# A change to a kernel

A Trainium2 kernel in raw Bass. Each change is traced through the code before it is run; then its result is given, and at the end why.

## The inputs

From the reference program:

~~~python
kernel_name = 'mk_adaln_d1_jaxref_r8_8dd2cb'
~~~

The reference program's inputs, by name, type and shape:

~~~text
L0_attn_feature: float32 [32, 256, 128]
L0_attn_wq_w: float32 [128, 128]
L0_attn_wq_b: float32 [128]
L0_attn_w2_w: float32 [128]
L0_attn_w2_b: float32 [1]
L0_attn_ln_g: float32 [128]
L0_attn_ln_b: float32 [128]
L0_ffn_router_w: float32 [128, 8]
L0_ffn_router_b: float32 [8]
L0_ffn_W1: float32 [8, 128, 512]
L0_ffn_b1: float32 [8, 512]
L0_ffn_W2: float32 [8, 512, 128]
L0_ffn_b2: float32 [8, 128]
L0_c: float32 [32, 128]
L0_wmod: float32 [128, 768]
~~~

## The kernel

This version passes the check below. Parts that the changes do not touch are left out, as marked.

~~~python
from contextlib import ExitStack
import concourse.bass as bass
from concourse import mybir
F32 = mybir.dt.float32
I32 = mybir.dt.int32
U32 = mybir.dt.uint32
ALU = mybir.AluOpType
ACT = mybir.ActivationFunctionType
AX = mybir.AxisListType
B, T, D = 32, 256, 128
W = 64
TB = 16
NBLK = T // TB
NSLOT = W // TB
G, GB = 4, B // 4
E, F = 8, 512
FC = F // 128
TOK = B * TB
NTOK = B * T
NROWT = NBLK * G
NSCAN = NBLK - NSLOT
LN_EPS = 1e-5
NFIRST = B // 4
MASKED = -1e37
TAKEN = -3e38
Q32 = 32
BY_QUADRANT = [g * GB + b8 for b8 in range(GB) for g in range(G)]
BY_QUADRANT_KEYS = [(g * GB + b8, k) for b8 in range(GB) for k in range(2) for g in range(G)]
CHUNKS = ((0, 6, 56), (6, 4, 42), (10, 3, 32), (13, 3, 32))
TILE0 = [sum(c[2] for c in CHUNKS[:n]) for n in range(len(CHUNKS))]
NTILES = sum(c[2] for c in CHUNKS)
MAXB = max(c[1] for c in CHUNKS)
MAXR = G * MAXB
MAXT = max(c[2] for c in CHUNKS)
RING = 8
LEAD = 5
for _blk0, _nb, _nt in CHUNKS:
    assert _nt >= 2 * G * _nb + E - 1
SEGMENTS = ((0, 3, None, 0, None), (3, 7, 0, 14, None), (7, 10, 1, 14, 0), (10, 12, 2, 16, 1))
TAIL = ((3, 32, (10, 11, 12)),)
TICKS = 21
STEP0 = 2
NEXT_Q = STEP0 + 8
STREAMS = {}
# ... lines 45 to 61 left out
def ring_uses(k, q):
    return (k - q + RING - 1) // RING
OUT, HIDDEN, RELU, OUTPUT, DONE = 1, 2, 3, 4, 5
def packed(k):
    return min(k // 2, 8)
CHUNK_USES = {}
WORD0, PACK = {}, {}
NWORDS = _streams()
def adaln_block_kernel(nc, feature, wq_w, wq_b, w2_w, w2_b, ln_g, ln_b, router_w, router_b,
                       W1, b1, W2, b2, c, wmod, out):
    h2_dram = nc.dram_tensor("h2_dram", [NTOK, D], F32, kind="Internal").ap()
    y_dram = nc.dram_tensor("y_dram", [1 + 2 * NTOK + 128 * NTILES + RING, D], F32, kind="Internal").ap()
    with ExitStack() as ctx:
        def sb(name, shape, dtype=F32):
            return ctx.enter_context(nc.sbuf_tensor(name, shape, dtype))
        def sem(name):
            return ctx.enter_context(nc.semaphore(name))
        ps_h = ctx.enter_context(nc.psum_tensor("ps_h", [128, 2, 512], F32))
        ps_y = ctx.enter_context(nc.psum_tensor("ps_y", [128, 512], F32))
        ps_x = ctx.enter_context(nc.psum_tensor("ps_x", [128, 512], F32))
        ps_wide = ctx.enter_context(nc.psum_tensor("ps_wide", [128, 1024], F32))
        ps_scan = ctx.enter_context(nc.psum_tensor("ps_scan", [128, 512], F32))
        ps_epi = ctx.enter_context(nc.psum_tensor("ps_epi", [128, 512], F32))
        x_sb = sb("x_sb", [128, NBLK, G, D])
        h_T = sb("h_T", [128, NBLK, TOK])
        w1_sb = sb("w1_sb", [128, E, F + FC])
        w2_sb = sb("w2_sb", [128, E, FC, D])
        ring_rows = sb("ring_rows", [128, 2, GB, D])
        ring_T = sb("ring_T", [128, B, W])
        q_blk = sb("q_blk", [128, B, Q32])
        score = sb("score", [128, GB, W])
        coef = score[:, :, :].rearrange("p b k -> p (b k)").rearrange("p (l c) -> p l c", c=Q32)
        prob = score
        o_rows = sb("o_rows", [128, GB, D])
        s_T = sb("s_T", [128, GB, 2, Q32])
        r_pad = sb("r_pad", [128, TB + 1, Q32])
        cross = sb("cross", [128, TB + 1, Q32])
        prod = sb("prod", [128, TB + 1, TB])
        wgt = sb("wgt", [128, TB, TB])
        coef_bd = sb("coef_bd", [128, GB, G, Q32])
        own_g = sb("own_g", [128, G])
        v_rows = sb("v_rows", [128, GB, D])
        prob_T = sb("prob_T", [128, GB, 2, Q32])
        mask = sb("mask", [128, NSLOT, W])
        below = sb("below", [128, TB])
        diag = sb("diag", [128, TB])
        unit = sb("unit", [128, 2 * TB - 1])
        ident = sb("ident", [128, 128])
        small = sb("small", [128, 16 * TB])
        m_score, m_old, z_part, z_zero, m_rel = (small[:, 8 * k:8 * k + 8] for k in range(5))
        neg_max = small[:, 64:64 + TB]
        z_inv = small[:, 144:145]
        tmp_r = sb("tmp_r", [128, TB, GB])
        tmp_d = sb("tmp_d", [128, TB, GB])
        col = sb("col", [128, TB + 1])
        gate_T = sb("gate_T", [128, 512])
        y_T = sb("y_T", [128, 512])
        z_sb = sb("z_sb", [128, G, D])
        h2_row = sb("h2_row", [128, G, D])
        h2_T = y_T
        stats = sb("stats", [128, G, 6])
        idle = sb("idle", [128, 1])
        mv = sb("mv", [128, G, 2])
        eps_t = sb("eps_t", [128, NROWT])
        mhalf = sb("mhalf", [128, NROWT])
        rstd = sb("rstd", [128, G])
        nmean = sb("nmean", [128, G])
        nmr = sb("nmr", [128, G])
        minus1 = sb("minus1", [128, G])
# ... lines 131 to 150 left out
        tot_flat = prod[:, :, :].rearrange("p a b -> p (a b)")
        inc_flat = wgt[:, :, :].rearrange("p a b -> p (a b)")
        tiles_e = sb("tiles_e", [128, E])
        tiles_to = sb("tiles_to", [128, E])
# ... lines 155 to 184 left out
        w2_col = sb("w2_col", [128, 1])
        w2b_col = sb("w2b_col", [128, 1])
        mod_T = sb("mod_T", [128, 2, B])
        g_scale = sb("g_scale", [128, G, D])
# ... lines 189 to 245 left out
        s_zg = sem("s_zg")
        s_x1 = sem("s_x1")
        s_lg = sem("s_lg")
        s_rt = sem("s_rt")
        s_etop = sem("s_etop")
        s_q_ps = sem("s_q_ps")
        s_q = sem("s_q")
        s_s_ps = sem("s_s_ps")
        s_sm = sem("s_sm")
        s_cen = sem("s_cen")
        s_ez = sem("s_ez")
        s_p = sem("s_p")
        s_pT = sem("s_pT")
        s_o_ps = sem("s_o_ps")
        s_o = sem("s_o")
        s_r_ps = sem("s_r_ps")
        s_r = sem("s_r")
        s_cross = sem("s_cross")
        s_max = sem("s_max")
        s_e = sem("s_e")
        s_prod = sem("s_prod")
        s_sum = sem("s_sum")
        s_zsum = sem("s_zsum")
        s_col = sem("s_col")
        s_row = sem("s_row")
        s_coef_T = sem("s_coef_T")
        s_coef = sem("s_coef")
        s_v_ps = sem("s_v_ps")
        s_v = sem("s_v")
        s_vT_ps = sem("s_vT_ps")
        s_vT = sem("s_vT")
        s_ring = sem("s_ring")
        s_rows = sem("s_rows")
        s_h2a = sem("s_h2a")
        s_h2r = sem("s_h2r")
        s_h2st = sem("s_h2st")
        s_h2ps = sem("s_h2ps")
# ... lines 283 to 304 left out
        def wait_apart(eng, semaphore, value):
            value = value if isinstance(value, int) else eng.snap(value)
            eng.wait_ge(s_const, 1)
            eng.wait_ge(semaphore, value)
        def load_rows(eng, n):
            eng.dma_start(rows_in[n % 4], feature[4 * n:4 * (n + 1)].rearrange("b (h p) d -> p (b h) d", p=128)
                          ).then_inc(s_x2[n % 4], 16)
        def norm_banks(n):
            return (ps_x, ps_y) if n % 2 == 0 else (ps_scan, ps_epi)
        @block.sync
        def _(sp):
# ... lines 316 to 322 left out
            sp.dma_start(w2_col[:, :], w2_w.rearrange("(d a) -> d a", a=1)).then_inc(s_attn_w, 16)
            sp.dma_start(w2b_col[:, :], w2_b.rearrange("(d a) -> d a", a=1).to_broadcast([128, 1])
                         ).then_inc(s_attn_w, 16)
            sp.dma_start(lng_bc, ln_g.rearrange("(a d) -> a d", a=1).to_broadcast([128, D])).then_inc(s_attn_w, 16)
            sp.dma_start(lnb_bc, ln_b.rearrange("(a d) -> a d", a=1).to_broadcast([128, D])).then_inc(s_attn_w, 16)
            sp.dma_start(rw_sb[:, :], router_w).then_inc(s_router, 16)
            sp.dma_start(rb_sb[:, :], router_b.rearrange("(a e) -> a e", a=1).to_broadcast([128, E])
                         ).then_inc(s_router, 16)
            sp.dma_start(b2_sb[:, :, :], b2.rearrange("(a e) d -> a e d", a=1)).then_inc(s_router, 16)
            for b in range(B):
                g, b8 = b // GB, b % GB
                sp.dma_start(x_sb[TB * b8:TB * (b8 + 1), :, g, :],
                             feature[b].rearrange("(k t) d -> t k d", t=TB)).then_inc(s_x, 16)
# ... lines 336 to 341 left out
            def store_values(s):
                slot = s % NSLOT
                sp.wait_ge(s_v, 2 * s + 2)
                for g in range(G):
                    row = Q32 * g + TB * (slot % 2)
                    sp.dma_start(ring_rows[row:row + TB, slot // 2, :, :],
                                 v_rows[Q32 * g:Q32 * g + TB, :, :]).then_inc(s_ring, 16)
            def store_h2(blk):
                sp.wait_ge(s_h2r, blk + 1)
                sp.dma_start(h2_dram[TOK * blk:TOK * (blk + 1), :].rearrange("(g p) d -> p g d", p=128),
                             h2_row[:, :, :]).then_inc(s_h2st, 16)
            def load_results(blk):
# ... lines 354 to 358 left out
                if blk >= 2:
                    sp.wait_ge(s_out[b], 16 * G * (blk // 2))
                else:
                    sp.wait_ge(s_shift, 1)
                for k in range(2):
# ... lines 364 to 367 left out
            def store_result(blk):
                sp.wait_ge(s_res, blk + 1)
                for g in range(G):
                    sp.dma_start(out[GB * g:GB * (g + 1), TB * blk:TB * (blk + 1), :],
                                 yc[:, blk % 2, 0, g, :]).then_inc(s_out[blk % 2], 16)
            def rows_stored(blocks):
                sp.wait_ge(s_ring, 16 * G * blocks + ROWS0)
                sp.sem_inc(s_rows, 1)
# ... lines 376 to 378 left out
            for s0, s1, _, _, comb in SEGMENTS:
                for s in range(s0, s1):
                    first = None if comb is None else CHUNKS[comb][0] + 2 * (s - s0)
                    if first is not None:
                        load_results(first)
# ... lines 384 to 398 left out
            sp.wait_ge(s_ring, 16 * G * NSCAN + ROWS0)
            sp.wait_ge(s_h2st, 16 * NBLK + SEED)
            for b in range(2):
                sp.wait_ge(s_out[b], 16 * G * (NBLK // 2))
            for q in range(RING):
                sp.wait_ge(s_give[q], 16 * CHUNK_USES[len(CHUNKS) - 1][q] + 16)
        @block.gpsimd
        def _(pool):
            n = [0]
            def order(ins):
                ins.then_inc(s_pool, 1)
                n[0] += 1
                pool.wait_ge(s_pool, n[0])
            order(pool.memset(ident[:, :], 0.0))
            order(pool.affine_select(out=ident[:, :], in_=ident[:, :], compare_op=ALU.not_equal, fill=1.0,
                                     base=0, pattern=[[-1, 128]], channel_multiplier=1))
            pool.sem_inc(s_ident, 1)
            order(pool.memset(mask[:, :, :], 0.0))
            order(pool.memset(below[:, :], 1.0))
            order(pool.memset(diag[:, :], 0.0))
            order(pool.memset(unit[:, :], 0.0))
            order(pool.memset(q_blk[:, :, :], 0.0))
            order(pool.memset(r_pad[:, 0:TB, :], 0.0))
            order(pool.memset(r_pad[:, TB, :], 1.0))
            order(pool.memset(coef_bd[:, :, :, :], 0.0))
            order(pool.memset(own_g[:, :], 0.0))
            for g in range(G):
                order(pool.memset(own_g[Q32 * g:Q32 * g + TB, g:g + 1], 1.0))
            order(pool.memset(eps_t[:, :], LN_EPS))
            order(pool.memset(mhalf[:, :], -0.5))
            order(pool.memset(minus1[:, :], -1.0))
            for e in range(E):
                order(pool.memset(rank_w[:, e:e + 1], float(E - e)))
            for i in range(8):
                order(pool.memset(pow8[:, i:i + 1], float(8 ** i)))
            pool.wait_ge(s_pool, n[0])
            order(pool.memset(unit[:, TB - 1:TB], 1.0))
            for g in range(G):
                rows = slice(Q32 * g, Q32 * (g + 1))
                order(pool.affine_select(out=below[rows, :], in_=below[rows, :], compare_op=ALU.is_gt, fill=0.0,
                                         base=0, pattern=[[-1, TB]], channel_multiplier=1))
                order(pool.affine_select(out=diag[rows, :], in_=diag[rows, :], compare_op=ALU.not_equal, fill=1.0,
                                         base=0, pattern=[[-1, TB]], channel_multiplier=1))
# ... lines 442 to 458 left out
            pool.wait_ge(s_pool, n[0])
            pool.memset(small[:, :], 0.0).then_inc(s_const, 1)
            for k in range(NFIRST):
                tiles = slice(8 * k, 8 * (k + 1))
# ... lines 463 to 468 left out
                if k == 2:
                    pool.wait_ge(s_x, 16 * B)
                    pool.wait_ge(s_pro, PRO_GATES)
                for blk in range(3 * (k - 2), min(3 * (k - 1), NBLK)) if k >= 2 else ():
                    m = pool.tensor_tensor(x_sb[:, blk, :, :], x_sb[:, blk, :, :], g_shift, ALU.add)
            m.then_inc(s_shift, 1)
# ... lines 475 to 477 left out
            def rstd_of(n_th):
                pool.wait_ge(s_mvv, n_th * G)
                pool.tensor_tensor(rstd[:, :], mv[:, :, 1], eps_t[:, 0:G], ALU.add).then_inc(s_var, 1)
                pool.tensor_tensor(nmean[:, :], mv[:, :, 0], minus1[:, :], ALU.mult).then_inc(s_var, 1)
                pool.wait_ge(s_var, 3 * n_th - 1)
                pool.tensor_tensor(rstd[:, :], rstd[:, :], mhalf[:, 0:G], ALU.pow).then_inc(s_var, 1)
                pool.wait_ge(s_var, 3 * n_th)
                pool.tensor_tensor(nmr[:, :], nmean[:, :], rstd[:, :], ALU.mult).then_inc(s_rs, 1)
            taken_by = [None] * RING
            def gather(key, n):
                chunk, k, _, tile0, _ = STREAMS[key]
                blk0, nb, _ = CHUNKS[chunk]
                q = n % k % RING
                if taken_by[q] is not None:
                    pool.wait_ge(s_xTp, taken_by[q] + 1)
                taken_by[q] = tile0 + n
                pool.indirect_dma_start(xg[:, q, :], None, h2_dram[0:TOK * (blk0 + nb), :],
                                        bass.IndirectOffsetOnAxis(take_row[:, tile0 + n:tile0 + n + 1], 0)
                                        ).then_inc(s_xg[q], 16)
            def scatter(key, n):
                _, k, _, tile0, _ = STREAMS[key]
                q = n % k % RING
                pool.wait_ge(s_yo, tile0 + n + 1 + SEED2)
                pool.indirect_dma_start(y_dram, bass.IndirectOffsetOnAxis(give_row[:, tile0 + n:tile0 + n + 1], 0),
                                        y_out[:, q, :], None).then_inc(s_give[q], 16)
            def begin(key):
                pool.wait_ge(s_tabs, STREAMS[key][0] + 1)
                blk0, nb, _ = CHUNKS[STREAMS[key][0]]
                pool.wait_ge(s_h2st, 16 * (blk0 + nb) + SEED)
                for n in range(LEAD):
                    gather(key, n)
            def body(blk, key, it):
                k, times = STREAMS[key][1:3] if key else (0, 0)
                for t in range(TICKS if blk is not None else k + DONE + 1):
                    if blk is not None and t == 1:
                        rstd_of(2 * blk + 1)
                    if blk is not None and t == EPI_NORM - 1:
                        rstd_of(2 * blk + 2)
                    if t < k and it * k + t + LEAD < k * times:
                        gather(key, it * k + t + LEAD)
                    if 0 <= t - DONE < k:
                        scatter(key, it * k + t - DONE)
            for blk in range(NSLOT - 1):
                body(blk, None, 0)
            for n, (s0, s1, chunk, _, _) in enumerate(SEGMENTS):
                key = ("seg", n) if chunk is not None else None
                if key:
                    begin(key)
# ... lines 526 to 532 left out
        def _(act):
            load_rows(act, 1)
            load_rows(act, 3)
            act.wait_ge(s_cond, 48)
            act.activation(c_exp, c_sb, ACT.Exp, scale=-1.0).then_inc(s_cexp, 1)
            act.wait_ge(s_moded, 1)
            for n in range(NFIRST):
                act.wait_ge(s_xt1, n + 1)
                for i in range(8):
                    b, half = 4 * n + i // 2, i % 2
                    m = act.activation(h_T[:, 8 * half:8 * (half + 1), TB * b:TB * (b + 1)],
                                       norm_banks(n)[i // 4][:, 128 * (i % 4):128 * (i % 4 + 1)].rearrange(
                                           "p (k t) -> p k t", t=TB),
                                       ACT.Identity, scale=mod_T[:, 1, b:b + 1], bias=mod_T[:, 0, b:b + 1])
                m.then_inc(s_h, 1)
            act.wait_ge(s_const, 1)
# ... lines 549 to 551 left out
            def tanh_values(blk, slot, done):
                wait_apart(act, s_yT, blk + SEED)
                wait_apart(act, s_vT, done)
                act.activation(gate_T[:, :].rearrange("p (b t) -> p b t", t=TB),
                               ring_T[:, :, bass.ds(slot * TB, TB)], ACT.Tanh).then_inc(s_tanh, 1)
            def scale_attn(blk, groups):
                if 0 in groups:
                    act.wait_ge(s_rs, 2 * blk + 1)
                for g in groups:
                    act.activation(z_sb[:, g, :], ps_epi[:, D * g:D * (g + 1)], ACT.Identity,
                                   scale=rstd[:, g:g + 1], bias=nmr[:, g:g + 1]).then_inc(s_z, 1)
            def normalise(blk, g):
                if g == 0:
                    wait_apart(act, s_rs, 2 * blk + 2)
                act.activation(z_sb[:, g, :], x_sb[:, blk, g, :], ACT.Identity,
                               scale=rstd[:, g:g + 1], bias=nmr[:, g:g + 1]).then_inc(s_xn, 1)
            def h2_cols(blk):
                act.wait_ge(s_h2ps, blk + 1)
                act.activation(h2_T[:, :], ps_epi[:, :], ACT.Copy).then_inc(s_h2, 1)
            def top_exp(blk):
                act.wait_ge(s_rt, blk * N_RT + RT_DTOP)
                act.activation(etop, dtop, ACT.Exp).then_inc(s_etop, 1)
            def queries_out(s):
                act.wait_ge(s_q_ps, s + 1)
                act.activation(q_blk[:, :, 0:TB], ps_scan[:, :].rearrange("p (b t) -> p b t", t=TB), ACT.Identity,
                               scale=w2_col[:, 0:1], bias=wqb_w2[:, 0:1]).then_inc(s_q, 1)
            def window_exp(s):
                act.wait_ge(s_cen, s + 1)
                act.activation(prob[:, :, :], score[:, :, :], ACT.Exp).then_inc(s_p, 1)
            def zero_exp(s):
                act.activation(z_zero, m_old, ACT.Exp, scale=-1.0, bias=w2b_col[:, 0:1]).then_inc(s_ez, 1)
            def old_rows(s):
                act.wait_ge(s_o_ps, s + 1 + SEED)
                act.activation(o_rows[:, :, :], ps_wide[:, :].rearrange("p (b d) -> p b d", d=D),
                               ACT.Copy).then_inc(s_o, 1)
            def values_out(s, half):
                act.wait_ge(s_v_ps, 2 * s + 1 + half)
                if half == 0:
                    act.wait_ge(s_ring, 16 * G * s + ROWS0)
                act.activation(v_rows[:, 4 * half:4 * half + 4, :],
                               ps_wide[:, 512 * half:512 * (half + 1)].rearrange("p (b d) -> p b d", d=D),
                               ACT.Copy).then_inc(s_v, 1)
            def step_exp(s, j):
                act.wait_ge(s_max, s * TB + j + 1)
                act.activation(wgt[:, j, 0:j + 1], cross[:, 0:j + 1, j], ACT.Exp,
                               bias=neg_max[:, j:j + 1]).then_inc(s_e, 1)
            def tile_cols(n, i):
                act.wait_ge(s_xTp, n + i + 1)
                act.wait_ge(s_h1, n + i + 1)
                act.activation(x_T[:, i % 2, :], ps_x[:, 0:128], ACT.Copy).then_inc(s_xT, 1)
            def relu(n, i, f):
                if f == 0:
                    act.wait_ge(s_h1, n + i + 1 + SEED2)
                    act.wait_ge(s_y, n + i + 1)
                m = act.activation(hid[:, i % 2, f, :], ps_h[:, i % 2, 128 * f:128 * (f + 1)], ACT.Relu,
                                   bias=w1_cur[:, i % 3, F + f:F + f + 1])
                if f == FC - 1:
                    m.then_inc(s_hid, 1)
            def tile_out(n, i, used):
                act.wait_ge(s_y, n + i + 1 + SEED2)
                act.wait_ge(s_give[i % RING], 16 * used + 16)
                act.activation(y_out[:, i % RING, :], ps_y[:, 0:128], ACT.Copy).then_inc(s_yo, 1)
            def body(s, blk, done, scan, key, it, n):
                k = STREAMS[key][1] if key else 0
                for t in range(TICKS if blk is not None else k + DONE + 1):
                    if scan:
                        if STEP0 <= t < STEP0 + TB:
# ... lines 619 to 654 left out
            for n, (s0, s1, chunk, k, _) in enumerate(SEGMENTS):
                key = ("seg", n) if chunk is not None else None
                with act.Fori(s0, s1) as s:
                    tile = s * k + (STREAMS[key][3] - s0 * k) if key else 0
                    body(s, s + NSLOT - 1, 2 * s + 2 + SEED2, True, key, s - s0, tile)
            body(None, NBLK - 1, None, False, None, 0, 0)
            for n in range(len(TAIL)):
# ... lines 662 to 664 left out
        def _(pe):
# ... lines 666 to 671 left out
            for n, k in enumerate((0, 1)):
                m = pe.matmul(ps_scan[:, B * n:B * (n + 1)], wmod_sb[:, D * k:D * (k + 1)], c_T,
                              start=True, stop=True)
            m.then_inc(s_mod, 1)
            pe.wait_ge(s_ctrep, 1)
            for dst, k in ((ps_wide[:, 0:512], 2), (ps_wide[:, 512:1024], 5), (ps_h[:, 0, :], 4), (ps_h[:, 1, :], 3)):
                for g in range(G):
                    m = pe.matmul(dst[:, D * g:D * (g + 1)], c_rep[:, g, :],
                                  wmod_sb[:, D * k:D * (k + 1)], start=True, stop=True)
            m.then_inc(s_gprod, 1)
            def transpose_groups(dst, src, sem_done):
                for g in range(G):
                    m = pe.transpose(dst[:, 128 * g:128 * (g + 1)], src[:, 128 * g:128 * (g + 1)], ident[:, :])
                m.then_inc(sem_done, 1)
# ... lines 686 to 695 left out
            for half in range(2):
                if half:
                    pe.wait_ge(s_ring, 1)
                else:
                    pe.wait_ge(s_vT, SEED2)
                    pe.wait_ge(s_pro, PRO_GATES)
                for b in range(B):
                    g, b8 = b // GB, b % GB
                    m = pe.matmul(ps_wide[Q32 * g:Q32 * (g + 1), 128 * b8:128 * (b8 + 1)],
                                  ring_T[:, b, Q32 * half:Q32 * (half + 1)], ident[:, :], start=True, stop=True)
                m.then_inc(s_rows_ps, 1)
            def y_to_rows(blk):
                pe.wait_ge(s_yT, blk + 1 + SEED)
                transpose_groups(ps_epi, y_T, s_ytok)
            def h2_to_cols(blk):
                pe.wait_ge(s_h2r, blk + 1)
                for g in range(G):
                    m = pe.transpose(ps_epi[:, 128 * g:128 * (g + 1)], h2_row[:, g, :], ident[:, :])
                m.then_inc(s_h2ps, 1)
            def logits(blk):
                pe.wait_ge(s_h2, blk + 1)
                for g in range(G):
                    m = pe.matmul(ps_epi[:, E * g:E * (g + 1)], h2_T[:, 128 * g:128 * (g + 1)], rw_sb[:, :],
                                  start=True, stop=True)
                m.then_inc(s_lg, 1)
            def queries(s):
                pe.wait_ge(s_r, s * N_R + SEED)
                pe.matmul(ps_scan[:, :], wq_sb[:, :], h_T[:, (s + NSLOT) % NBLK, :], start=True,
                          stop=True).then_inc(s_q_ps, 1)
            def scores(s):
                pe.wait_ge(s_q, s + 1)
                wait_apart(pe, s_vT, 2 * s + SEED2)
                for b in BY_QUADRANT:
                    g, b8 = b // GB, b % GB
                    m = pe.matmul(ps_scan[Q32 * g:Q32 * (g + 1), W * b8:W * (b8 + 1)], q_blk[:, b, :],
                                  ring_T[:, b, :], start=True, stop=True)
                m.then_inc(s_s_ps, 1)
            def cross_scores(s):
                wait_apart(pe, s_pT, s + 1)
                for b, k in BY_QUADRANT_KEYS:
                        g, b8 = b // GB, b % GB
                        quad = slice(Q32 * g, Q32 * (g + 1))
                        m = pe.matmul(ps_scan[quad, TB * b8:TB * (b8 + 1)], s_T[quad, b8, k, :],
                                      prob_T[quad, b8, k, 0:TB], start=(k == 0), stop=(k == 1))
                m.then_inc(s_r_ps, 1)
            def weigh_old(s):
                wait_apart(pe, s_rows, s + 1)
                for b, k in BY_QUADRANT_KEYS:
                        g, b8 = b // GB, b % GB
                        quad = slice(Q32 * g, Q32 * (g + 1))
                        m = pe.matmul(ps_wide[quad, D * b8:D * (b8 + 1)], prob_T[quad, b8, k, :],
                                      ring_rows[quad, k, b8, :], start=(k == 0), stop=(k == 1))
                m.then_inc(s_o_ps, 1)
            def values_cols(s):
                for half in range(2):
                    wait_apart(pe, s_coef, 2 * s + 1 + half)
                    if half == 0:
                        pe.wait_ge(s_o, s + 1)
                    for b8 in range(4 * half, 4 * half + 4):
                        at = 512 * half + G * TB * (b8 % 4)
                        m = pe.matmul(ps_wide[:, at:at + G * TB], o_rows[:, b8, :],
                                      coef_bd[:, b8, :, 0:TB], start=True, stop=True)
                    m.then_inc(s_vT_ps, 1)
            def values_rows(s, half):
                for b8 in range(4 * half, 4 * half + 4):
                    m = pe.matmul(ps_wide[:, D * b8:D * (b8 + 1)], coef_bd[:, b8, :, :], o_rows[:, b8, :],
                                  start=True, stop=True)
                m.then_inc(s_v_ps, 1)
            def route(n):
# ... lines 765 to 768 left out
                pe.matmul(ps_epi[:, 256:256 + E * nr], ones[:, :], pick[:, 0:nr, :], start=True,
                          stop=True).then_inc(s_rank, 1)
                for m in range(2 * t0, 2 * (t0 + nr)):
                    q, c, r = m // 4, m // 2 % 2, m % 2
# ... lines 773 to 776 left out
            def tile_transpose(n, i, used):
                pe.wait_ge(s_xg[i % RING], 16 * used + 16)
                pe.wait_ge(s_xT, n + i + 1)
                pe.transpose(ps_x[:, 0:128], xg[:, i % RING, :], ident[:, :]).then_inc(s_xTp, 1)
            def tile_hidden(n, i):
                pe.wait_ge(s_xT, n + i + 1 + SEED)
                pe.wait_ge(s_w1c, n + i + 1)
                pe.wait_ge(s_hid, n + i + 1)
                for f in range(FC):
                    m = pe.matmul(ps_h[:, i % 2, 128 * f:128 * (f + 1)], w1_cur[:, i % 3, 128 * f:128 * (f + 1)],
                                  x_T[:, i % 2, :], start=True, stop=True)
                m.then_inc(s_h1, 1)
            def tile_output(n, i, e):
                pe.wait_ge(s_hid, n + i + 1 + SEED2)
                pe.wait_ge(s_yo, n + i + SEED2)
                for f in range(FC):
                    pe.matmul(ps_y[:, 0:128], hid[:, i % 2, f, :], w2_sb[:, e, f, :], start=(f == 0), stop=False)
                pe.matmul(ps_y[:, 0:128], ones[0:1, :], b2_sb[0:1, e, :], start=False, stop=True).then_inc(s_y, 1)
            pe.wait_ge(s_attn_w, 16 * 6)
            pe.wait_ge(s_router, 16 * 3)
# ... lines 797 to 849 left out
        def _(dve):
            n = [0]
            def order(ins):
                ins.then_inc(s_pro, 1)
                n[0] += 1
                dve.wait_ge(s_pro, n[0])
# ... lines 856 to 881 left out
            def first_stats(k):
                dve.wait_ge(s_x2[k % 4], 16 * (k // 4 + 1))
                for i in range(8):
                    m = dve.bn_stats(st_all[:, 8 * k + i, :], rows_in[k % 4][:, i, :])
                m.then_inc(s_st1, 1)
                dve.wait_ge(s_st1, k + 1)
                for i in range(8):
                    m = dve.bn_aggr(mv_all[:, 8 * k + i, :], st_all[:, 8 * k + i, :])
                m.then_inc(s_mv1, 1)
            def first_scale(k):
                dve.wait_ge(s_rstd1, 2 * k + 2)
                for i in range(8):
                    n_th = 8 * k + i
                    m = dve.tensor_scalar(rows_in[k % 4][:, i, :], rows_in[k % 4][:, i, :], mv_all[:, n_th, 0:1],
                                          rstd_all[:, n_th:n_th + 1], ALU.subtract, ALU.mult)
                m.then_inc(s_xn1, 1)
            first_stats(0)
            first_stats(1)
            def clip(dst, src):
                order(dve.tensor_copy(ga_sb, src))
                order(dve.scalar_tensor_tensor(ga_abs, ga_sb, -1.0, ga_sb, ALU.mult, ALU.max))
                order(dve.tensor_scalar(ga_abs, ga_abs, 0.25, None, ALU.max))
                order(dve.tensor_scalar(ga_sgn, ga_sb, 0.0, 2.0, ALU.is_ge, ALU.mult))
                order(dve.scalar_tensor_tensor(dst, ga_sgn, -1.0, ga_abs, ALU.add, ALU.mult))
# ... lines 906 to 933 left out
            def gate_h(blk):
                dve.wait_ge(s_tanh, blk + 1)
                dve.scalar_tensor_tensor(y_T[:, :], gate_T[:, :], 1.0, h_T[:, blk, :], ALU.add,
                                         ALU.mult).then_inc(s_yT, 1)
            def norm_stats(src, n_th):
                for g in range(G):
                    m = dve.bn_stats(stats[:, g, :], src(g))
                m.then_inc(s_st, 1)
                dve.wait_ge(s_st, n_th)
                dve.tensor_copy(idle[:, :], stats[:, G - 1, 0:1])
                for g in range(G):
                    dve.bn_aggr(mv[:, g, :], stats[:, g, :]).then_inc(s_mvv, 1)
            def stats_attn(blk):
                dve.wait_ge(s_ytok, blk + 1)
                norm_stats(lambda g: ps_epi[:, D * g:D * (g + 1)], blk + 1)
# ... lines 949 to 978 left out
            def over_e(v):
                return v.unsqueeze(2).to_broadcast([128, G, E])
            def over_g(v):
                return v.unsqueeze(1).to_broadcast([128, G, E])
            def route_a(blk):
                k = [0]
                def step(ins):
                    ins.then_inc(s_rt, 1)
                    k[0] += 1
                    dve.wait_ge(s_rt, blk * N_RT + k[0])
# ... lines 989 to 1006 left out
                def step(ins, last=False):
                    ins.then_inc(s_rt, 1)
                    k[0] += 1
                    if not last:
                        dve.wait_ge(s_rt, blk * N_RT + k[0])
# ... lines 1012 to 1018 left out
            def route(n):
# ... lines 1020 to 1024 left out
                def step(ins):
                    ins.then_inc(s_route, 1)
                    n_route[0] += 1
                    dve.wait_ge(s_route, n_route[0])
# ... lines 1029 to 1037 left out
                count = pick[:, 0:nr, :].rearrange("p r e -> p (r e)").rearrange("p (e k) -> p e k", e=E)
                step(dve.tensor_tensor(count, inc[:, :, nr - 1:nr].to_broadcast([128, E, nr]),
                                       tile_lim[:, 0:nr].unsqueeze(1).to_broadcast([128, E, nr]), ALU.is_gt))
                step(dve.tensor_reduce(tiles_e[:, :], count, AX.X, ALU.add))
                step(dve.tensor_tensor_scan(tiles_to[:, :], ones[:, 0:E], tiles_e[:, :], 0.0, ALU.mult, ALU.add))
                step(dve.tensor_tensor(base_e[:, :], tiles_to[:, :], tiles_e[:, :], ALU.subtract))
                step(dve.tensor_tensor(inc, inc, tot, ALU.subtract))
                step(dve.scalar_tensor_tensor(inc, base_e[:, :].unsqueeze(2).to_broadcast([128, E, nr]),
                                              128.0, inc, ALU.mult, ALU.add))
                step(dve.tensor_tensor(pick[:, 0:nr, :], rank, inc.rearrange("p e r -> p r e"), ALU.add))
                for k, hot in enumerate((hot1, hot2)):
                    step(dve.tensor_tensor(scratch[k], pick[:, 0:nr, :], hot[:, rows, :], ALU.mult))
                    step(dve.tensor_reduce(slot_f[:, k, 0:nr], scratch[k], AX.X, ALU.add))
                step(dve.tensor_copy(slot_i[:, :, 0:nr], slot_f[:, :, 0:nr]))
                step(dve.tensor_scalar(part_i[:, 0, :, 0:nr], slot_i[:, :, 0:nr], 127, None, ALU.bitwise_and))
# ... lines 1053 to 1056 left out
                for q in range(t0 // 2, (t0 + nr) // 2):
                    two, h = slice(2 * q, 2 * q + 2), q % 2
                    if q >= 2:
                        dve.wait_ge(s_tab, 4 * (q - 1))
                    dve.tensor_tensor(oh_lo[h], iota_q[:, :].unsqueeze(1).unsqueeze(1).to_broadcast([128, 2, 2, 128]),
                                      lo_f[:, :, two].unsqueeze(3).to_broadcast([128, 2, 2, 128]), ALU.is_equal)
                    dve.tensor_tensor(oh_hi[h][:, :, :, 0:nt],
                                      iota_q[:, 0:nt].unsqueeze(1).unsqueeze(1).to_broadcast([128, 2, 2, nt]),
                                      hi_f[:, :, two].unsqueeze(3).to_broadcast([128, 2, 2, nt]),
                                      ALU.is_equal).then_inc(s_hi, 1)
                    dve.wait_ge(s_hi, q + 1)
                    dve.tensor_tensor(oh_hi[h][:, :, :, 0:nt], oh_hi[h][:, :, :, 0:nt],
                                      token1[:, :, two].unsqueeze(3).to_broadcast([128, 2, 2, nt]),
                                      ALU.mult).then_inc(s_oh, 1)
                ends = z_flat[:, 0:nt * (E - 1)].rearrange("p (j e) -> p j e", e=E - 1)
                step(dve.tensor_tensor(ends, iota_q[:, 0:nt].unsqueeze(2).to_broadcast([128, nt, E - 1]),
                                       tiles_to[:, 0:E - 1].unsqueeze(1).to_broadcast([128, nt, E - 1]), ALU.is_ge))
                step(dve.tensor_reduce(exp_f[:, 0:nt], ends, AX.X, ALU.add))
                word0, m, words = PACK[n]
                in_words = exp_f[:, 0:nt].rearrange("p (w i) -> p w i", i=m)
                step(dve.tensor_tensor(in_words, in_words, pow8[:, 0:m].unsqueeze(1).to_broadcast([128, words, m]),
                                       ALU.mult))
                step(dve.tensor_reduce(word_f[:, 0:words], in_words, AX.X, ALU.add))
                step(dve.tensor_copy(experts[:, word0:word0 + words], word_f[:, 0:words]))
                dve.wait_ge(s_tab, 2 * (t0 + nr))
                number, less, second, empty, away = (tab[:, k, 0:nt] for k in range(5))
                step(dve.tensor_copy(number, ps_epi[:, 0:nt]))
                step(dve.tensor_scalar(less, number, -1.0, 0.0, ALU.add, ALU.max))
                step(dve.tensor_scalar(second, number, float(NTOK), -float(NTOK), ALU.is_gt, ALU.mult))
                step(dve.tensor_tensor(take_row[:, tiles], less, second, ALU.add))
# ... lines 1087 to 1092 left out
            def tile_weights(n, i, e):
                wait_apart(dve, s_hid, n + (i if i >= 3 else SEED2))
                dve.tensor_copy(w1_cur[:, i % 3, :], w1_sb[:, e, :]).then_inc(s_w1c, 1)
            def combine(i, blk, b, half):
# ... lines 1097 to 1107 left out
                elif i < 3 * G:
                    dve.tensor_tensor(y1, y1, g_ffn[:, g, :], ALU.mult).then_inc(s_cmb, 1)
                else:
                    m = dve.tensor_tensor(y1, y1, x_sb[:, blk, g, :], ALU.add)
                    m.then_inc(s_cmb if i < 4 * G - 1 else s_res, 1)
            def window_max(s):
                dve.wait_ge(s_s_ps, s + 1)
                dve.scalar_tensor_tensor(score[:, :, :], ps_scan[:, :].rearrange("p (b k) -> p b k", k=W),
                                         w2b_col[:, 0:1],
                                         mask[:, s % NSLOT, :].unsqueeze(1).to_broadcast([128, GB, W]),
                                         ALU.add, ALU.add).then_inc(s_sm, 1)
                dve.wait_ge(s_sm, s * N_SM + 1)
                dve.tensor_reduce(m_score, score[:, :, :], AX.X, ALU.max).then_inc(s_sm, 1)
                dve.wait_ge(s_sm, s * N_SM + 2)
                dve.tensor_scalar(m_old, m_score, w2b_col[:, 0:1], None, ALU.max).then_inc(s_sm, 1)
                dve.wait_ge(s_sm, s * N_SM + 3)
                dve.tensor_tensor(score[:, :, :], score[:, :, :], m_old.unsqueeze(2).to_broadcast([128, GB, W]),
                                  ALU.subtract).then_inc(s_cen, 1)
                dve.transpose(s_T[:, :, :, :].rearrange("p b k i -> p (b k) i"),
                              ps_scan[:, :].rearrange("p (n c) -> p n c", c=Q32))
            def window_sum(s):
                dve.wait_ge(s_p, s + SEED + 1)
                dve.wait_ge(s_o_ps, s + SEED)
                dve.transpose(prob_T[:, :, :, :].rearrange("p b k i -> p (b k) i"),
                              prob[:, :, :].rearrange("p b (k c) -> p (b k) c", c=Q32)).then_inc(s_pT, 1)
                dve.tensor_scalar(m_rel, m_old, w2b_col[:, 0:1], None, ALU.subtract).then_inc(s_sm, 1)
                dve.wait_ge(s_sm, s * N_SM + 4)
                dve.tensor_tensor(tmp_d[:, :, :], diag[:, :].unsqueeze(2).to_broadcast([128, TB, GB]),
                                  m_rel.unsqueeze(1).to_broadcast([128, TB, GB]), ALU.mult).then_inc(s_sm, 1)
                dve.tensor_reduce(z_part, prob[:, :, :], AX.X, ALU.add).then_inc(s_sm, 1)
                dve.wait_ge(s_sm, s * N_SM + 6)
                dve.wait_ge(s_ez, s + 1)
                dve.tensor_tensor(r_pad[:, TB, 0:GB], z_part, z_zero, ALU.add).then_inc(s_sm, 1)
            def build_system(s):
                dve.wait_ge(s_r_ps, s + 1)
                r_v = ps_scan[:, 0:GB * TB].rearrange("p (b j) -> p j b", j=TB)
                dve.tensor_tensor(tmp_r[:, :, :], r_v, below[:, :].unsqueeze(2).to_broadcast([128, TB, GB]),
                                  ALU.mult).then_inc(s_r, 1)
                dve.wait_ge(s_r, s * N_R + SEED + 1)
                dve.wait_ge(s_sm, (s + 1) * N_SM)
                dve.tensor_tensor(r_pad[:, 0:TB, 0:GB], tmp_r[:, :, :], tmp_d[:, :, :], ALU.add).then_inc(s_r, 1)
                dve.wait_ge(s_r, s * N_R + SEED + 2)
                dve.transpose(cross[:, :, :], r_pad[:, :, :]).then_inc(s_r, 1)
                dve.wait_ge(s_r, s * N_R + SEED + 3)
                dve.tensor_copy(cross[:, 0:TB, TB], cross[:, TB, 0:TB]).then_inc(s_cross, 1)
            def step_max(s, j):
                if j == 0:
                    dve.wait_ge(s_cross, s + 1)
                else:
                    dve.wait_ge(s_col, s * TB + j)
                dve.tensor_reduce(neg_max[:, j:j + 1], cross[:, 0:j + 1, j], AX.X, ALU.max,
                                  negate=True).then_inc(s_max, 1)
            def step_mix(s, j, place):
                dve.wait_ge(s_e, s * TB + j + 1)
                if j:
                    dve.wait_ge(s_row, s * TB + j)
                dve.scalar_tensor_tensor(prod[:, TB, 0:j + 1], wgt[:, j, 0:j + 1], 1.0, cross[:, 0:j + 1, TB],
                                         ALU.mult, ALU.mult, accum_out=col[:, TB:TB + 1]).then_inc(s_zsum, 1)
                dve.tensor_tensor(prod[:, 0:TB, 0:j + 1], cross[:, 0:j + 1, 0:TB].rearrange("p l i -> p i l"),
                                  wgt[:, j, 0:j + 1].unsqueeze(1).to_broadcast([128, TB, j + 1]),
                                  ALU.mult).then_inc(s_prod, 1)
                dve.wait_ge(s_zsum, s * TB + j + 1)
                dve.reciprocal(z_inv, col[:, TB:TB + 1]).then_inc(s_sum, 1)
                place(4 * j + 1)
                dve.wait_ge(s_prod, s * TB + j + 1)
                dve.tensor_reduce(col[:, 0:TB], prod[:, 0:TB, 0:j + 1], AX.X, ALU.add).then_inc(s_sum, 1)
                place(4 * j + 2)
                dve.wait_ge(s_sum, 2 * (s * TB + j + 1))
                dve.tensor_scalar(cross[:, j, 0:TB + 1], col[:, :], z_inv, None, ALU.mult).then_inc(s_col, 1)
                place(4 * j + 3)
            def step_row(s, j):
                dve.scalar_tensor_tensor(cross[:, 0:j + 1, j], wgt[:, j, 0:j + 1], z_inv,
                                         unit[:, TB - 1 - j:TB], ALU.mult, ALU.mult).then_inc(s_row, 1)
            def coefficients(s):
                dve.wait_ge(s_row, s * TB + TB)
                dve.transpose(coef[:, :, :], cross[:, 0:TB, :]).then_inc(s_coef_T, 1)
                dve.wait_ge(s_coef_T, s + 1)
                for half in range(2):
                    some = slice(4 * half, 4 * half + 4)
                    dve.tensor_tensor(coef_bd[:, some, :, 0:TB].rearrange("p b g l -> p g b l"),
                                      coef[:, :, some].rearrange("p l b -> p b l").unsqueeze(1).to_broadcast(
                                          [128, G, 4, TB]),
                                      own_g[:, :].unsqueeze(2).unsqueeze(3).to_broadcast([128, G, 4, TB]),
                                      ALU.mult).then_inc(s_coef, 1)
            def values_cols(s, half):
                wait_apart(dve, s_vT_ps, 2 * s + 1 + half)
                some = slice(4 * half, 4 * half + 4)
                dve.tensor_copy(ring_T[:, :, bass.ds((s % NSLOT) * TB, TB)].rearrange(
                                    "p (g b) t -> p g b t", g=G)[:, :, some, :],
                                ps_wide[:, 512 * half:512 * half + 4 * G * TB].rearrange(
                                    "p (b g t) -> p g b t", g=G, t=TB)
                                ).then_inc(s_vT, 1)
# ... lines 1200 to 1203 left out
            def body(s, blk, scan, key, it, n, comb, more=True):
                k = STREAMS[key][1] if key else 0
                m = packed(k)
                words = [dve.value_load(experts[0:1, bass.ds(it * (k // m) + WORD0[key] + w, 1)], min_val=0,
                                        max_val=8 ** m - 1) for w in range(k // m)] if k else []
                def place(p):
                    if blk is not None and p < 4 * TB:
                        epilogue(p, blk)
                    if p % 2 and p // 32 < len(comb):
                        combine(p % 32 // 2, *comb[p // 32])
                for t in range(TICKS if blk is not None else k + DONE):
                    j = t - STEP0
                    if scan and t == 1:
                        window_sum(s)
                    if blk is not None and t == 1:
                        stats_attn(blk)
                    if scan and t == 1:
                        build_system(s)
                    if scan and 0 <= j < TB:
                        step_max(s, j)
                        if j:
                            step_row(s, j - 1)
                        if 0 <= t - OUT < k:
                            i = t - OUT
                            tile_weights(n, i, words[i // m] // 8 ** (i % m) % 8)
                        place(4 * j)
                        step_mix(s, j, place)
                    elif j >= 0 and not scan:
                        for p in range(4):
                            place(4 * j + p)
                    if scan and j == TB:
                        dve.wait_ge(s_col, s * TB + TB)
                        step_row(s, TB - 1)
                        coefficients(s)
                    if blk is not None and j == TB:
                        route_a(blk)
                    if scan and j == TB:
                        values_cols(s, 0)
                        values_cols(s, 1)
                    if blk is not None and j == TB:
                        route_b(blk)
                        if more:
                            gate_h(blk + 1)
                    if scan and j == TB:
                        window_max(s + 1)
                    i = t - OUT
                    if 0 <= i < k and not (scan and 0 <= j < TB):
                        tile_weights(n, i, words[i // m] // 8 ** (i % m) % 8)
            gate_h(0)
            window_max(0)
            with dve.Fori(0, NSLOT - 1) as blk:
                body(None, blk, False, None, 0, 0, ())
            for n, (s0, s1, chunk, k, comb) in enumerate(SEGMENTS):
                key = ("seg", n) if chunk is not None else None
                with dve.Fori(s0, s1) as s:
                    tile = s * k + (STREAMS[key][3] - s0 * k) if key else 0
                    pair = ()
                    if comb is not None:
                        first = CHUNKS[comb][0]
                        assert first % 2 == 0
                        pair = [(s * 2 + (first - 2 * s0 + b), b, s + (first // 2 - s0)) for b in range(2)]
                    body(s, s + NSLOT - 1, True, key, s - s0, tile, pair)
                if n < len(CHUNKS) - 1:
                    route(n)
            body(None, NBLK - 1, False, None, 0, 0, (), more=False)
            route(len(CHUNKS) - 1)
            for n, (_, _, blocks) in enumerate(TAIL):
                key = ("tail", n)
                body(None, None, False, key, 0, STREAMS[key][3], [(blk, blk % 2, blk // 2) for blk in blocks])
            for blk in range(CHUNKS[-1][0], NBLK):
                for i in range(4 * G):
                    combine(i, blk, blk % 2, blk // 2)
SEED = 1
SEED2 = 2
ROWS0 = 2
PRO_SILU, PRO_CT, PRO_GATES = 3, 4, 19
RT_DTOP, N_RT = 13, 16
N_SM, N_R = 7, 3
EPI_NORM = STEP0 + 8
EPI_COLS = STEP0 + 14
EPI_LOGITS = STEP0 + 15
P_SCALE, P_RES, P_STATS, P_AGGR, P_MOD, P_SHIFT = 4, 8, 16, 24, 40, 48
_INS = ['L0_attn_feature', 'L0_attn_wq_w', 'L0_attn_wq_b', 'L0_attn_w2_w', 'L0_attn_w2_b', 'L0_attn_ln_g',
        'L0_attn_ln_b', 'L0_ffn_router_w', 'L0_ffn_router_b', 'L0_ffn_W1', 'L0_ffn_b1', 'L0_ffn_W2',
        'L0_ffn_b2', 'L0_c', 'L0_wmod']
_OUTS = [((32, 256, 128), 'float32')]
def kernel(**inputs):
    import numpy as _np
    import concourse.bacc as _bacc
    from concourse import mybir as _mybir
    from concourse.bass_utils import run_bass_kernel_spmd as _run
    nc = _bacc.Bacc("TRN2", target_bir_lowering=False, num_devices=1)
    arrays, args = {}, []
    for name in _INS:
        a = _np.ascontiguousarray(inputs[name])
        arrays[f"in_{name}_dram"] = a
        args.append(nc.dram_tensor(f"in_{name}_dram", a.shape, _mybir.dt.from_np(a.dtype), kind="ExternalInput").ap())
    for i, (shape, dtype) in enumerate(_OUTS):
        dt = _mybir.dt.from_np(_np.dtype(dtype))
        args.append(nc.dram_tensor(f"out_{i}_dram", shape, dt, kind="ExternalOutput").ap())
# ... lines 1304 to 1308 left out
~~~

## The check

Each version is built for the chip and then run in the instruction-level simulator with its race detector on. The run must end, and the outputs must be finite and agree with the reference within bounds. A version can fail by a data race, a semaphore race, a deadlock, NaN or inf, wrong values, a read of memory that it has not written, or a refusal by the build. The simulator fills memory that was never written with NaN and refuses most reads of bytes that still belong to an earlier tile.

## Change 1, to the kernel above

~~~diff
--- before.py
+++ after.py
@@ -94,8 +94,8 @@
         prob = score
         o_rows = sb("o_rows", [128, GB, D])
         s_T = sb("s_T", [128, GB, 2, Q32])
-        r_pad = sb("r_pad", [128, TB + 1, Q32])
-        cross = sb("cross", [128, TB + 1, Q32])
+        r_pad = sb("r_pad", [128, TB + 2, Q32])
+        cross = sb("cross", [128, TB + 2, Q32])
         prod = sb("prod", [128, TB + 1, TB])
         wgt = sb("wgt", [128, TB, TB])
         coef_bd = sb("coef_bd", [128, GB, G, Q32])
@@ -108,8 +108,8 @@
         unit = sb("unit", [128, 2 * TB - 1])
         ident = sb("ident", [128, 128])
         small = sb("small", [128, 16 * TB])
-        m_score, m_old, z_part, z_zero, m_rel = (small[:, 8 * k:8 * k + 8] for k in range(5))
-        neg_max = small[:, 64:64 + TB]
+        m_score, m_old, z_part, z_zero = (small[:, 8 * k:8 * k + 8] for k in range(4))
+        neg_max = cross[:, TB + 1, 0:TB]
         z_inv = small[:, 144:145]
         tmp_r = sb("tmp_r", [128, TB, GB])
         tmp_d = sb("tmp_d", [128, TB, GB])
@@ -261,7 +261,6 @@
         s_r_ps = sem("s_r_ps")
         s_r = sem("s_r")
         s_cross = sem("s_cross")
-        s_max = sem("s_max")
         s_e = sem("s_e")
         s_prod = sem("s_prod")
         s_sum = sem("s_sum")
@@ -414,12 +413,13 @@
                                      base=0, pattern=[[-1, 128]], channel_multiplier=1))
             pool.sem_inc(s_ident, 1)
             order(pool.memset(mask[:, :, :], 0.0))
-            order(pool.memset(below[:, :], 1.0))
+            order(pool.memset(below[:, :], -1.0))
             order(pool.memset(diag[:, :], 0.0))
             order(pool.memset(unit[:, :], 0.0))
             order(pool.memset(q_blk[:, :, :], 0.0))
             order(pool.memset(r_pad[:, 0:TB, :], 0.0))
             order(pool.memset(r_pad[:, TB, :], 1.0))
+            order(pool.memset(r_pad[:, TB + 1, :], 0.0))
             order(pool.memset(coef_bd[:, :, :, :], 0.0))
             order(pool.memset(own_g[:, :], 0.0))
             for g in range(G):
@@ -592,8 +592,11 @@
                                ps_wide[:, 512 * half:512 * (half + 1)].rearrange("p (b d) -> p b d", d=D),
                                ACT.Copy).then_inc(s_v, 1)
             def step_exp(s, j):
-                act.wait_ge(s_max, s * TB + j + 1)
-                act.activation(wgt[:, j, 0:j + 1], cross[:, 0:j + 1, j], ACT.Exp,
+                if j == 0:
+                    act.wait_ge(s_cross, s + 1)
+                else:
+                    act.wait_ge(s_col, s * N_COL + 2 * j)
+                act.activation(wgt[:, j, 0:j + 1], cross[:, 0:j + 1, j], ACT.Exp, scale=-1.0,
                                bias=neg_max[:, j:j + 1]).then_inc(s_e, 1)
             def tile_cols(n, i):
                 act.wait_ge(s_xTp, n + i + 1)
@@ -1130,10 +1133,12 @@
                 dve.wait_ge(s_o_ps, s + SEED)
                 dve.transpose(prob_T[:, :, :, :].rearrange("p b k i -> p (b k) i"),
                               prob[:, :, :].rearrange("p b (k c) -> p (b k) c", c=Q32)).then_inc(s_pT, 1)
-                dve.tensor_scalar(m_rel, m_old, w2b_col[:, 0:1], None, ALU.subtract).then_inc(s_sm, 1)
+                dve.tensor_scalar(r_pad[:, TB + 1, 0:GB], m_old, -1.0, w2b_col[:, 0:1], ALU.mult, ALU.add
+                                  ).then_inc(s_sm, 1)
                 dve.wait_ge(s_sm, s * N_SM + 4)
                 dve.tensor_tensor(tmp_d[:, :, :], diag[:, :].unsqueeze(2).to_broadcast([128, TB, GB]),
-                                  m_rel.unsqueeze(1).to_broadcast([128, TB, GB]), ALU.mult).then_inc(s_sm, 1)
+                                  r_pad[:, TB + 1, 0:GB].unsqueeze(1).to_broadcast([128, TB, GB]), ALU.mult
+                                  ).then_inc(s_sm, 1)
                 dve.tensor_reduce(z_part, prob[:, :, :], AX.X, ALU.add).then_inc(s_sm, 1)
                 dve.wait_ge(s_sm, s * N_SM + 6)
                 dve.wait_ge(s_ez, s + 1)
@@ -1150,13 +1155,6 @@
                 dve.transpose(cross[:, :, :], r_pad[:, :, :]).then_inc(s_r, 1)
                 dve.wait_ge(s_r, s * N_R + SEED + 3)
                 dve.tensor_copy(cross[:, 0:TB, TB], cross[:, TB, 0:TB]).then_inc(s_cross, 1)
-            def step_max(s, j):
-                if j == 0:
-                    dve.wait_ge(s_cross, s + 1)
-                else:
-                    dve.wait_ge(s_col, s * TB + j)
-                dve.tensor_reduce(neg_max[:, j:j + 1], cross[:, 0:j + 1, j], AX.X, ALU.max,
-                                  negate=True).then_inc(s_max, 1)
             def step_mix(s, j, place):
                 dve.wait_ge(s_e, s * TB + j + 1)
                 if j:
@@ -1174,6 +1172,9 @@
                 place(4 * j + 2)
                 dve.wait_ge(s_sum, 2 * (s * TB + j + 1))
                 dve.tensor_scalar(cross[:, j, 0:TB + 1], col[:, :], z_inv, None, ALU.mult).then_inc(s_col, 1)
+                if j + 1 < TB:
+                    dve.scalar_tensor_tensor(neg_max[:, j + 1:TB], col[:, j + 1:TB], z_inv, neg_max[:, j + 1:TB],
+                                             ALU.mult, ALU.min).then_inc(s_col, 1)
                 place(4 * j + 3)
             def step_row(s, j):
                 dve.scalar_tensor_tensor(cross[:, 0:j + 1, j], wgt[:, j, 0:j + 1], z_inv,
@@ -1220,7 +1221,6 @@
                     if scan and t == 1:
                         build_system(s)
                     if scan and 0 <= j < TB:
-                        step_max(s, j)
                         if j:
                             step_row(s, j - 1)
                         if 0 <= t - OUT < k:
@@ -1232,7 +1232,7 @@
                         for p in range(4):
                             place(4 * j + p)
                     if scan and j == TB:
-                        dve.wait_ge(s_col, s * TB + TB)
+                        dve.wait_ge(s_col, (s + 1) * N_COL)
                         step_row(s, TB - 1)
                         coefficients(s)
                     if blk is not None and j == TB:
@@ -1279,6 +1279,7 @@
 PRO_SILU, PRO_CT, PRO_GATES = 3, 4, 19
 RT_DTOP, N_RT = 13, 16
 N_SM, N_R = 7, 3
+N_COL = 2 * TB - 1
 EPI_NORM = STEP0 + 8
 EPI_COLS = STEP0 + 14
 EPI_LOGITS = STEP0 + 15
~~~

### Trace

1. Hunks in order.
- `r_pad` and `cross` grow from 17 to 18 rows of 32 fp32.
- `m_rel` is dropped; `neg_max` moves from `small[:, 64:80]` to `cross[:, 17, 0:16]`.
- Semaphore `s_max` is removed.
- `below` starts at -1.0; `r_pad` row 17 is memset to 0.
- `step_exp` waits on `s_cross` (j=0) or `s_col` (j>0) and uses `scale=-1.0`.
- `window_sum` writes `r_pad[:, 17, 0:8]` and reads it for `tmp_d`.
- `step_max` and its call are gone.
- `step_mix` gains a running-min update of `neg_max[:, j+1:16]` that increments `s_col`.
- The end-of-scan wait becomes `(s + 1) * N_COL`, with `N_COL = 31`.

2. Space. Each buffer grows by one row of 128 bytes, 256 bytes per partition together. The growth is small and the full total cannot be formed.

3. Signs. `affine_select(... is_gt, fill=0.0)` keeps `below` where partition > column, so it is now -1 strictly below the diagonal. `tmp_r` is thus -R. The new `tensor_scalar` gives `m_old * -1.0 + w2b`, the negative of the old m_rel, so `tmp_d` is negated too. `r_pad[:, 0:16, 0:8]` is the exact negative of before. Row 16 holds z_part + z_zero, which keeps its sign. The transpose works on 32x32 blocks, so `cross[b, l, i] = r_pad[i, l, b]`, and row 17 gives `neg_max[b, i] = -m_rel_i`.

4. Is the running min the old negated max? Column i was maximised over rows 0..i after rows 0..i-1 had been rewritten. Row i still held its diagonal, m_rel_i. The seed is the negated diagonal. Step j writes `cross[:, j, i] = col[i] * z_inv`, and the new instruction takes the min of that same product with `neg_max[i]` for i>j. For i=1: seed, then step 0. For i=7: seed and steps 0..6. For i=15: seed and steps 0..14. This matches, including the factors.

5. Does the negated matrix reach the coefficients? `step_row(j)` overwrites `cross[0:j+1, j]` with zeros and `wgt[j]*z_inv` on the last row, since `unit` is 1 at column 15 only. Those are positive, and later rows mix them with positive weights into columns below j. Negative scores sit only in columns not yet solved, and each is cleared when its turn comes. Column 16 holds z and stays positive. The final `cross[:, 0:TB, :]` has the old meaning.

6. Exponent. Before: exp(cross - max). Now: `-1.0 * cross' + neg_max`, the same number. Lanes b>=8 of each quadrant see `r_pad` row 17 columns 8..31, memset to 0, so neg_max is 0, each weight is 1 and the sum stays positive. No NaN arises there.

7. Who writes row 17 first? Pool's memset precedes the `s_const` increment, as the memsets of rows 0..16 do. The DVE writes columns 0:8 before `s_sm` step 4 and waits for it before `tmp_d`. `build_system` waits `(s+1)*7` before its add, then `s_r` +2 before the transpose, so the transpose sees row 17. Window counts are 3 in `window_max` and 4 in `window_sum`: 7, unchanged. Rewriting row 17 in scan s+1 follows the previous scan's `s_r` +3 wait. Closed.

8. `s_col` count. Steps 0..14 give 2 each and step 15 gives 1: 31 per scan. ACT at j=1 of scan 0 waits 2, at j=8 waits 16, at j=15 waits 30. In scan 1, j=1 waits 33. Each value needs both increments of the preceding step, from one FIFO engine. The end wait is 31, 62 and so on. At j=0, `s_cross` comes after the DVE waited for the transpose, so both the column and neg_max[0] are present. No cycle: DVE waits `s_e`, and ACT waits for the earlier DVE work only.

9. Hazards of the new min. It reads `col` and `z_inv` after `wait_ge(s_sum, 2 * (...))`. Its old `neg_max` came from the previous step's min. Step j first passes `s_e`, which ACT raises only after `s_col` reached 2j, so the earlier write has completed. Its range j+1..15 never includes neg_max[j], which ACT reads. The next step's writes to `col` also lie behind `s_e`.

10. Which waits left with `step_max`? It held the DVE on `s_cross` and `s_col`. Reads of `cross` in `step_mix(j)` are covered through `s_e`. `wgt` writes by ACT follow `s_cross` of the same scan, hence all older DVE reads, the route scratch `inc_flat` included. One access lost its direct wait: `step_row(j-1)` writes `cross[0:j, j-1]`, including element [j-1, j-1], shortly after `tensor_scalar` wrote row j-1.

11. Is that write-after-write ordered? For j=1 both write `cross[:, 0, 0]`; for j=8, `cross[:, 7, 7]`. Between them stand the new min and `place(4*j+3)`; no printed `s_col` wait does. Both run on VectorE, whose queue the Trainium skill's VectorE and PSUM pages describe as strict FIFO with a pipeline drain after each operation. Those pages warn that the drain does not make a read-after-write safe. `step_row` does not read `cross`; its inputs `wgt` and `z_inv` were already waited for. Stale-read measurements therefore do not apply to it, but the skill does not promise the write-after-write order outright. In-order streaming writes with a full instruction between them leave the later value standing. A detector strict about two writes of one engine could still object. At j=16 the wait of 31 covers the last case.

12. Does ACT's read of column j meet DVE's write of column j-1? They are different elements, and the earlier order allowed the same overlap after `s_max`. The final transpose waits `s_row`, behind the `s_col` wait. Closed.

13. Legality. The min is a `scalar_tensor_tensor` in SBUF with a [128,1] scalar, and its output coincides exactly with its second input. The `tensor_scalar` mixes one immediate and one pointer scalar, both fp32. All operands start at partition 0, and the transpose covers 18 blocks of 32 columns. `_streams`, `epilogue`, `combine` and the route interiors are partly left out; nothing printed shows another user of `m_rel`, `s_max` or the old neg_max columns.

14. Weighing. Algebra, counts and first writes all agree. The riskiest new access is `step_row(j-1)` rewriting the diagonal element without a direct `s_col` wait. It is supported by VectorE's FIFO order and the intervening min, while a data race report remains the main alternative. The forecast is a pass.

Verdict before the run: it passes the check (chance of passing: 62 in 100).

### Result

The version failed with a data race.

~~~text
RaceCondition: Single-core race (core 0)
WRITE(cross) without proper synchronization with prior op WRITE(cross) which is DVE instruction #406, but this WRITE is only synchronized with DVE instructions through #405.
Prior Instruction I-10295 : DVE TensorScalarPtr wait:S[s_sum]>=R[DVE_tmp_10292] out=[dt.float32@cross_set:[[576, 128], [1, 17]]] in=[dt.float32@col_set:[[17, 128], [1, 17]], dt.float32@small_set+144:[[256, 128], [1, 1]]] op0=AluOpType.mult reverse0=False op1=AluOpType.bypass reverse1=False apply_transpose=False is_tensor_scalar_addr=False is_scalar_tensor_tensor=False is_tensor_tensor_scan=False negate_second_output=False  update:S[s_col]++1
Current Instruction I-10297 : DVE TensorScalarPtr out=[dt.float32@cross_set:[[576, 128], [32, 1]]] in=[dt.float32@wgt_set:[[256, 128], [1, 1]], dt.float32@small_set+144:[[256, 128], [1, 1]], dt.float32@unit_set+15:[[31, 128], [1, 1]]] op0=AluOpType.mult reverse0=False op1=AluOpType.mult reverse1=False apply_transpose=False is_tensor_scalar_addr=False is_scalar_tensor_tensor=True is_tensor_tensor_scan=False negate_second_output=False  update:S[s_row]++1
~~~

## Trying a fix

Steps 10 and 11 found this pair: I-10295, DVE #406, is `tensor_scalar` writing row 0 of `cross`, and I-10297 is `step_row` writing `cross[:, 0, 0]`. Sync through #405 shows that queue order with the min between supplies no completion wait; `s_col` must.

~~~diff
--- before.py
+++ after.py
@@ -1223,4 +1223,5 @@
                     if scan and 0 <= j < TB:
                         if j:
+                            dve.wait_ge(s_col, s * N_COL + 2 * j)
                             step_row(s, j - 1)
                         if 0 <= t - OUT < k:
~~~

Before `step_row(s, j - 1)`, steps 0 to j-1 of the scan have raised `s_col` by 2j, so the wait covers both the row write and the min for every j from 1 to 15; 31 already covers the last. Both increments precede the wait in the DVE's own program, so no deadlock arises, and no space is added. A fault hidden behind this first report remains the main risk, a modest one. Chance of passing: 88 in 100.

The patched version passed the check.

The run confirms that a direct `s_col` wait before `step_row(s, j - 1)` clears the reported race and that no other fault stops the check; the patched version was not run on a chip. The patch cures the fault. It also waits for the min, which `step_row` does not need: the row write brings the count to `s * N_COL + 2 * j - 1`. The wait could also stand inside `step_row`, as `s * N_COL + 2 * j + 1` in that function's own `j`, which gives 31 per scan at the last step.

## Why change 1 failed

The message gives the rule: an overlapping later write needs synchronization with the prior one, even when both run on the DVE. Before the change, `step_max(s, j)` ran ahead of `step_row(s, j - 1)`, and its `dve.wait_ge(s_col, s * TB + j)` supplied this.

Harm on a chip is unclear. The Trainium skill's VectorE page measured stale same-engine reads after writes, removed by one intervening DVE op; this pair is two writes with the min between.

The trace in hindsight. Step 11 went wrong in its conclusion. It noted that "no printed `s_col` wait does" order the pair and that a strict detector could object, yet settled on "In-order streaming writes with a full instruction between them leave the later value standing". That let queue order stand in for a completion wait.

The printed code pointed the other way: the old end of the scan had `dve.wait_ge(s_col, s * TB + TB)` just before `step_row(s, TB - 1)`, which guards the same kind of pair at the last step, and the change kept a wait there.

Step 14 repeated the error by resting the pass on FIFO order. The running-min and count arguments of steps 4 and 8 hold, and the patched version passed with those parts unchanged.

To carry over. When a semaphore wait goes out with the instruction it served, list every later access that relied on it, same-engine writes over writes included. An overlapping pair of DVE writes that no wait or explicit drain orders, directly or through other waits, is a race for this checker, whatever the queue order.
